# Expert-tile phase: per-expert views of the split weights on TensorE, and the bf16 copy of the transposed hidden rows moved between engines

A Trainium2 kernel in raw Bass, reviewed for correctness before it was run.

## The reference

~~~python
import numpy as np
import jax
import jax.numpy as jnp
def _softmax(x, axis=-1):
    return jax.nn.softmax(x, axis=axis)
def _gelu(x):
    return jax.nn.gelu(x, approximate=True)
def _silu(x):
    return jax.nn.silu(x)
def _sigmoid(x):
    return jax.nn.sigmoid(x)
def _layernorm(x, axis=-1, eps=1e-05):
    m = jnp.mean(x, axis=axis, keepdims=True)
    v = jnp.var(x, axis=axis, keepdims=True)
    return (x - m) / jnp.sqrt(v + eps)
def _scatter_add(tgt, idx, src, axis=0):
    return tgt.at[idx].add(src)
def _segment_sum(src, seg, n):
    return jax.ops.segment_sum(src, seg, n)
kernel_name = 'mk_seq_postln_d1_jaxref_r4_4de256'
def setup_inputs(seed: int=0):
    np.random.seed(seed)
    _w = jnp.asarray
    def _L0_attn_setup():
        import jax, jax.numpy as jnp
        import numpy as np
        HIDDEN = 256
        HEADS = 16
        key = jax.random.key(seed)
        ks = jax.random.split(key, 7)
        s = 1.0 / np.sqrt(HIDDEN)
        return {'x': jax.random.normal(ks[0], (4, 1024, HIDDEN), dtype=jnp.float32), 'Wq': jax.random.uniform(ks[1], (HIDDEN, HIDDEN), jnp.float32, -s, s), 'bq': jax.random.uniform(ks[2], (HIDDEN,), jnp.float32, -s, s), 'Wk': jax.random.uniform(ks[3], (HIDDEN, HIDDEN), jnp.float32, -s, s), 'bk': jax.random.uniform(ks[4], (HIDDEN,), jnp.float32, -s, s), 'Wv': jax.random.uniform(ks[5], (HIDDEN, HIDDEN), jnp.float32, -s, s), 'bv': jax.random.uniform(ks[6], (HIDDEN,), jnp.float32, -s, s)}
    _L0_attn_in = _L0_attn_setup()
    def _L0_ffn_setup():
        import jax, jax.numpy as jnp
        import numpy as np
        TOP_K = 2
        E = 8
        D = 256
        F = 512
        B, S = (2, 256)
        key = jax.random.key(seed)
        ks = jax.random.split(key, 8)
        sc = 0.02
        return {'x_bsD': jax.random.normal(ks[0], (B, S, D), dtype=jnp.float32), 'router_DE': jax.random.normal(ks[1], (D, E), dtype=jnp.float32) * sc, 'w_in_shared_FD': jax.random.normal(ks[2], (F, D), dtype=jnp.float32) * sc, 'w_out_shared_DF': jax.random.normal(ks[3], (D, F), dtype=jnp.float32) * sc, 'w_swiglu_FD': jax.random.normal(ks[4], (F, D), dtype=jnp.float32) * sc, 'w_in_eDF': jax.random.normal(ks[5], (E, D, F), dtype=jnp.float32) * sc, 'w_swiglu_eDF': jax.random.normal(ks[6], (E, D, F), dtype=jnp.float32) * sc, 'w_out_eFD': jax.random.normal(ks[7], (E, F, D), dtype=jnp.float32) * sc}
    _L0_ffn_in = _L0_ffn_setup()
    _d = {'L0_attn_x': _L0_attn_in['x'], 'L0_attn_Wq': _L0_attn_in['Wq'], 'L0_attn_bq': _L0_attn_in['bq'], 'L0_attn_Wk': _L0_attn_in['Wk'], 'L0_attn_bk': _L0_attn_in['bk'], 'L0_attn_Wv': _L0_attn_in['Wv'], 'L0_attn_bv': _L0_attn_in['bv'], 'L0_ffn_router_DE': _L0_ffn_in['router_DE'], 'L0_ffn_w_in_shared_FD': _L0_ffn_in['w_in_shared_FD'], 'L0_ffn_w_out_shared_DF': _L0_ffn_in['w_out_shared_DF'], 'L0_ffn_w_swiglu_FD': _L0_ffn_in['w_swiglu_FD'], 'L0_ffn_w_in_eDF': _L0_ffn_in['w_in_eDF'], 'L0_ffn_w_swiglu_eDF': _L0_ffn_in['w_swiglu_eDF'], 'L0_ffn_w_out_eFD': _L0_ffn_in['w_out_eFD']}
    _x0 = _d['L0_attn_x']
    _d['L0_attn_x'] = jax.random.normal(jax.random.fold_in(jax.random.key(seed), 1), (16, 512, 256), dtype=_x0.dtype)
    del _x0
    return _d
def reference(L0_attn_x, L0_attn_Wq, L0_attn_bq, L0_attn_Wk, L0_attn_bk, L0_attn_Wv, L0_attn_bv, L0_ffn_router_DE, L0_ffn_w_in_shared_FD, L0_ffn_w_out_shared_DF, L0_ffn_w_swiglu_FD, L0_ffn_w_in_eDF, L0_ffn_w_swiglu_eDF, L0_ffn_w_out_eFD):
    def _L0_attn_ref(x, Wq, bq, Wk, bk, Wv, bv):
        import jax, jax.numpy as jnp
        import numpy as np
        HIDDEN = 256
        HEADS = 16
        batch, len_, hidden = x.shape
        xh = x.reshape(batch, HEADS, len_ // HEADS, hidden)
        q = jnp.einsum('bhcd,ed->bhce', xh, Wq) + bq
        k = jnp.einsum('bhcd,ed->bhce', xh, Wk) + bk
        v = jnp.einsum('bhcd,ed->bhce', xh, Wv) + bv
        score = jax.nn.softmax(jnp.einsum('bhce,bhke->bhck', q, k), axis=-1)
        out = jnp.einsum('bhck,bhke->bhce', score, v)
        return out.reshape(batch, len_, hidden)
    def _L0_ffn_ref(x_bsD, router_DE, w_in_shared_FD, w_out_shared_DF, w_swiglu_FD, w_in_eDF, w_swiglu_eDF, w_out_eFD):
        import jax, jax.numpy as jnp
        import numpy as np
        TOP_K = 2
        E = 8
        D = 256
        F = 512
        B, S = (2, 256)
        b, s, d = x_bsD.shape
        x_aD = x_bsD.reshape(-1, d)
        a = x_aD.shape[0]
        scores_aE = x_aD @ router_DE
        topv_aK, topi_aK = jax.lax.top_k(scores_aE, TOP_K)
        masked_aE = jnp.full_like(scores_aE, -jnp.inf)
        masked_aE = masked_aE.at[jnp.arange(a)[:, None], topi_aK].set(topv_aK)
        gates_Ea = jax.nn.sigmoid(masked_aE.astype(jnp.float32)).astype(x_aD.dtype).T
        routed_in_EaD = x_aD[None, :, :] * gates_Ea[:, :, None]
        routed_in_EaD = jax.lax.stop_gradient(routed_in_EaD)
        mid_EaF = jnp.einsum('ead,edf->eaf', routed_in_EaD, w_in_eDF)
        sw_EaF = jnp.einsum('ead,edf->eaf', routed_in_EaD, w_swiglu_eDF)
        h_EaF = jax.nn.silu(mid_EaF) * sw_EaF
        out_EaD = jnp.einsum('eaf,efd->ead', h_EaF, w_out_eFD)
        shared_aF = jax.nn.silu(x_aD @ w_in_shared_FD.T) * (x_aD @ w_swiglu_FD.T)
        shared_out_aD = jax.lax.stop_gradient(shared_aF @ w_out_shared_DF.T)
        out_aD = shared_out_aD + jnp.sum(out_EaD, axis=0)
        return out_aD.reshape(b, s, d)
    x = L0_attn_x
    x = _layernorm(x + _L0_attn_ref(x, L0_attn_Wq, L0_attn_bq, L0_attn_Wk, L0_attn_bk, L0_attn_Wv, L0_attn_bv), axis=-1)
    x = _layernorm(x + _L0_ffn_ref(x, L0_ffn_router_DE, L0_ffn_w_in_shared_FD, L0_ffn_w_out_shared_DF, L0_ffn_w_swiglu_FD, L0_ffn_w_in_eDF, L0_ffn_w_swiglu_eDF, L0_ffn_w_out_eFD), axis=-1)
    return x
_drawn_inputs = setup_inputs
def setup_inputs(seed=0):
    import zlib
    import numpy as np
    out = dict(_drawn_inputs(seed))
    spreads = {}
    factors = {'L0_attn_bk': 64.0,
     'L0_ffn_router_DE': 5.506,
     'L0_ffn_w_in_eDF': 4.782,
     'L0_ffn_w_swiglu_eDF': 4.761,
     'L0_ffn_w_out_eFD': 4.756,
     'L0_ffn_w_in_shared_FD': 7.612,
     'L0_ffn_w_out_shared_DF': 7.51,
     'L0_ffn_w_swiglu_FD': 7.511}
    for name, (base, spread) in spreads.items():
        noise = np.random.default_rng([zlib.crc32(name.encode()), seed]).standard_normal(out[name].shape)
        drawn = base * np.exp(spread * noise) if base else spread * noise
        out[name] = jnp.asarray(drawn.astype(out[name].dtype))
    for name, factor in factors.items():
        out[name] = (out[name] * factor).astype(out[name].dtype)
    return out
~~~

## The kernel before

This version passed the check below.

Parts that the change does not touch are left out, as marked.

~~~python
from contextlib import ExitStack
import concourse.bass as bass
from concourse import mybir
from concourse.bass import IndirectOffsetOnAxis, ds
ALU = mybir.AluOpType
ACT = mybir.ActivationFunctionType
AX = mybir.AxisListType
F32 = mybir.dt.float32
F32R = mybir.dt.float32r
BF16 = mybir.dt.bfloat16
I32 = mybir.dt.int32
U32 = mybir.dt.uint32
P = 128
D = 256
DC = D // P
F = 512
FC = F // P
HALF = 3 * F
E = 8
TOP_K = 2
TOKENS = 16 * 512
BLOCK = 32
HALVES = 2 * E
NT = 4
GROUP = NT * P
GROUPS = TOKENS // GROUP
TILES = (TOP_K * TOKENS + E * (P - 1)) // P
QBLOCKS = TOKENS // P + 1
QROWS = QBLOCKS * P
ROW = D + E
RING = 4
TAIL = (TILES - 1) // RING * RING
EPS = 1e-5
OFF_BLOCK = -1e30
BIG = 3e38
RSQRT_MAGIC = 0x5F3759DF
NEWTON = 3
def at_least(eng, sem, n):
    if not isinstance(n, int) or n > 0:
        eng.wait_ge(sem, n)
def build(nc, x, wqT, wkT, wvT, bq, bk, bv, router, w_in_shT, w_sw_shT, w_out_shT, w_in, w_sw, w_out,
          ident, mask, tri, experts, out):
    with ExitStack() as ctx:
        ends = {}
        def sb(name, shape, dt=F32):
            a = ctx.enter_context(nc.sbuf_tensor(name, shape, dt))
# ... lines 47 to 53 left out
        def sem(name):
            return ctx.enter_context(nc.semaphore(name))
        bank = [ctx.enter_context(nc.psum_tensor(f"bank{i}", [P, 512], F32)) for i in range(8)]
# ... lines 57 to 137 left out
        h_hi = over("h_hi", "x_rows", [P, FC, P], 0)
        h_lo = over("h_lo", "x_rows", [P, FC, P], F)
        h_b = flat(pT[:, 0:2, :]).bitcast(BF16).rearrange("p (c k) -> p c k", c=FC)
        gate = [sb(f"gate{i}", [P, 1]) for i in range(2)]
        gate_j = sb("gate_j", [P, E])
# ... lines 143 to 145 left out
        queues = nc.dram_tensor("queues", [E * QROWS + P, ROW], F32, kind="Internal").ap()
        x1_dram = nc.dram_tensor("x1_dram", [TOKENS, D], F32, kind="Internal").ap()
        y_dram = nc.dram_tensor("y_dram", [TILES * P, D], F32, kind="Internal").ap()
# ... lines 149 to 153 left out
        wo_g = w_out.rearrange("e (h c p) d -> p (e h) c d", h=2, c=FC // 2)
        z1 = [rows[:, :, 0:D] for rows in x1row]
        free = flat(w_hi[:, :, :])
        z1_hi = free[:, 0:DC * GROUP].rearrange("p (k n) -> p k n", k=DC)
        z1_lo = free[:, DC * GROUP:2 * DC * GROUP].rearrange("p (k n) -> p k n", k=DC)
        h3_hi = free[:, 2048:2048 + FC * GROUP].rearrange("p (c n) -> p c n", c=FC)
        h3_lo = free[:, 4096:4096 + FC * GROUP].rearrange("p (c n) -> p c n", c=FC)
        rows_of = flat(w_lo[:, :, :]).bitcast(F32)
        h3 = [rows_of[:, 7168 + i * GROUP:7168 + (i + 1) * GROUP] for i in range(2)]
        act3 = [rows_of[:, 6144 + i * GROUP:6144 + (i + 1) * GROUP] for i in range(2)]
# ... lines 164 to 251 left out
        h_lo_ok = sem("h_lo_ok")
        h_b_ok = sem("h_b_ok")
        y_ps = sem("y_ps")
        y2_ok = sem("y2_ok")
# ... lines 256 to 275 left out
        def wait_apart(eng, sem_, n):
            n = n if isinstance(n, int) else eng.snap(n)
            eng.wait_ge(ident_in, 16)
            at_least(eng, sem_, n)
        def groups(eng, body, ahead):
            for g in range(ahead):
# ... lines 282 to 297 left out
        def _(sp):
            sp.dma_start(ident_sb[:, :], ident).then_inc(ident_in, 16)
            sp.dma_start(x_sb[0], x_g[0]).then_inc(x_in[0], 16)
            for i, src in enumerate((wqT, wkT, wvT)):
                sp.dma_start(w_raw[:, i * DC * D:(i + 1) * DC * D].rearrange("p (k e) -> p k e", k=DC),
                             src.rearrange("(k p) e -> p k e", p=P)).then_inc(attn_in[i], 16)
# ... lines 304 to 311 left out
            def phase1(g, par):
                if not (isinstance(g, int) and g < 2):
                    store_x1(g - 2, par)
                if not (isinstance(g, int) and g == 0):
                    if not (isinstance(g, int) and g + 1 == GROUPS):
                        sp.wait_ge(y_ok, g)
                        sp.dma_start(x_sb[1 - par], x_g[g + 1] if isinstance(g, int) else x_g[ds(g + 1, 1)].rearrange("a p t d -> p (a t) d"))\
                          .then_inc(x_in[1 - par], 16)
                    load_half(g - 1, w_raw)
            def load_half(g, raw):
                at_least(sp, w_lo_ok, g)
                for i, src in enumerate((wi_g, ws_g)):
                    sp.dma_start(raw[:, i * F:(i + 1) * F], src[:, ds(g, 1), :].rearrange("p a f -> p (a f)")).then_inc(expert_in, 16)
                sp.dma_start(raw[:, 2 * F:3 * F].rearrange("p (c d) -> p c d", d=D),
                             wo_g[:, ds(g, 1), :, :].rearrange("p a c d -> p (a c) d")).then_inc(expert_in, 16)
            def store_x1(g, par):
                sp.wait_ge(x1_act, g + 1)
                sp.wait_ge(x1_dve, g + 1)
                dst = x1_g[g] if isinstance(g, int) else x1_g[ds(g, 1)].rearrange("a p t d -> p (a t) d")
                sp.dma_start(dst, x1row[par][:, :, 0:D]).then_inc(x1_stored[par], 16)
            sp.wait_ge(qkv_lo_ok, 3)
            phase1(0, 0)
# ... lines 334 to 346 left out
            for e in range(E):
                end = sp.value_load(end_i[0:1, e:e + 1], min_val=e * QROWS, max_val=e * QROWS + TOKENS)
                sp.dma_start(queues[ds(end, P), :], zero_row[:, :]).then_inc(padded, 16)
            for s in range(2):
                sp.wait_ge(scattered[s], 16 * TOP_K * NT * GROUPS // 2)
# ... lines 352 to 356 left out
            def load_xs(t, r):
                if not (isinstance(t, int) and t < RING):
                    sp.wait_ge(xsT_ps, t - RING + 1)
                    sp.wait_ge(gate_ok, t - RING + 1)
                b = sp.value_load(tile_bi[0:1, ds(t, 1)], min_val=0, max_val=E * QBLOCKS)
                sp.dma_start(xs[r], queues[ds(b * P, P), :]).then_inc(xs_in[r], 16)
            def store_y(t, r):
                sp.wait_ge(y2_ok, t + 1)
                sp.dma_start(y_dram[ds(t * P, P), :], y2[r]).then_inc(y_stored[r], 16)
            for t in range(RING):
                load_xs(t, t)
# ... lines 368 to 376 left out
            def z_load(g, par):
                if not isinstance(g, int) or g >= 2:
                    sp.wait_ge(z1T_ps, g - 1)
                    sp.wait_ge(za_ok, g - 1)
                src = x1_g[g] if isinstance(g, int) else x1_g[ds(g, 1)].rearrange("a p t d -> p (a t) d")
                sp.dma_start(z1[par], src).then_inc(z1_in[par], 16)
            def z_store(g):
                sp.wait_ge(o_ok, g + 1)
                dst = out_g[g] if isinstance(g, int) else out_g[ds(g, 1)].rearrange("a p t d -> p (a t) d")
                sp.dma_start(dst, o_sb[:, :, :]).then_inc(o_stored, 16)
            def phase3(g, par):
                z_load(g, par)
# ... lines 389 to 404 left out
        def _(pool):
# ... lines 406 to 416 left out
            def split_expert(g, raw=w_raw):
                pool.wait_ge(w_hi_ok, g + 1)
                pool.tensor_tensor(w_lo[:, ds(g, 1), :].rearrange("p a n -> p (a n)"), raw[:, :],
                                   f32(w_hi[:, ds(g, 1), :].rearrange("p a n -> p (a n)")), ALU.subtract).then_inc(w_lo_ok, 1)
            def add_bias(g, par):
                pool.wait_ge(xT_ps, g * DC + DC)
# ... lines 423 to 435 left out
            n = 0
            for m, src in enumerate((w_in_shT, w_sw_shT, w_out_shT)):
                k = src.shape[0] // P
                for half in range(2):
                    c = slice(half * k // 2, (half + 1) * k // 2)
                    rows = shared_raw.rearrange("p (k n) -> p k n", k=k // 2)
                    if n > 0:
                        pool.wait_ge(shared_lo_ok, n)
                    pool.dma_start(rows,
                                   src.rearrange("(h k p) n -> h p k n", h=2, p=P)[half]).then_inc(shared_in, 16)
                    n += 1
                    pool.wait_ge(shared_in, 16 * n)
                    pool.tensor_copy(shared_hi[m][:, c, :], rows).then_inc(shared_hi_ok, 1)
                    pool.wait_ge(shared_hi_ok, n)
                    pool.tensor_tensor(shared_lo[m][:, c, :], rows, f32(shared_hi[m][:, c, :]), ALU.subtract).then_inc(shared_lo_ok, 1)
            for r in range(RING):
                pool.wait_ge(y_stored[r], 16 * len(range(r, TILES, RING)))
            def gather(g, par):
                pool.wait_ge(zc_ok, g + 1)
                pool.tensor_copy(group_slots[par][:, :], yslot_i[:, ds(g * (TOP_K * NT), TOP_K * NT)]).then_inc(slots_here, 1)
                wait_apart(pool, slots_here, g + 1)
                for j in range(TOP_K * NT):
# ... lines 458 to 474 left out
        def _(pe):
            def chunk_transposes(rows, dst, k):
                for t in range(NT):
                    mm = pe.transpose(dst[:, t * P:(t + 1) * P], rows[:, t, k * P:(k + 1) * P], ident_sb[:, :])
                return mm
            def project(w, dst, c, sig, w_ready):
                if w_ready:
                    pe.wait_ge(qkv_lo_ok, w + 1)
                for n, (wp, rows) in enumerate(((w_qkv_hi, xT_hi), (w_qkv_lo, xT_hi), (w_qkv_hi, xT_lo))):
                    for k in range(DC):
                        mm = pe.matmul(dst[:, :], wp[:, w * DC + k, c * P:(c + 1) * P], rows[:, k, :],
                                       start=(n == 0 and k == 0), stop=(n == 2 and k == DC - 1))
                mm.then_inc(sig, 1)
# ... lines 488 to 526 left out
            def stage(g, par, prev, more):
# ... lines 528 to 532 left out
                pe.wait_ge(x_lo_ok, g + 1)
                at_least(pe, v_ok, g)
                project(0, bank[3], 0, q_ps, not prev)
                if prev:
# ... lines 537 to 547 left out
                for t in range(NT):
                    for n, (rows, w) in enumerate(((xT_hi, w_qkv_hi), (xT_hi, w_qkv_lo), (xT_lo, w_qkv_hi))):
                        for k in range(DC):
                            mm = pe.matmul(bank[3 + t // 2][:, (t % 2) * D:(t % 2 + 1) * D], rows[:, k, t * P:(t + 1) * P],
                                           w[:, 2 * DC + k, :], start=(n == 0 and k == 0), stop=(n == 2 and k == DC - 1))
                mm.then_inc(v_ps, 1)
                pe.wait_ge(k_ok, g + 1)
                at_least(pe, pT_ok, g)
                for t in range(NT):
                    for k in range(DC):
                        c = slice(t * P, (t + 1) * P)
                        mm = pe.matmul(bank[2][:, c], qT[:, k, c], kT[:, k, c], start=(k == 0), stop=(k == DC - 1))
                mm.then_inc(s_ps, 1)
                if more:
                    x_T(g + 1, 1 - par, 0)
                if prev:
                    x1_T(g - 1, 1 - par)
                if more:
                    x_T(g + 1, 1 - par, 1)
            def x_T(g, par, k):
                pe.wait_ge(x_in[par], (g - par) * 8 + 16)
                chunk_transposes(x_sb[par], bank[k], k).then_inc(xT_ps, 1)
            pe.wait_ge(ident_in, 16)
            x_T(0, 0, 0)
            x_T(0, 0, 1)
            stages(pe, stage)
            last = GROUPS - 1
            logits(last - 1)
            probs_T(last)
            probs_v(last)
            ranks(last - 1)
            x1_T(last, last % 2)
            logits(last)
            ranks(last)
            pe.wait_ge(count_ok, GROUPS)
            pe.wait_ge(place_ok, GROUPS)
            pe.wait_ge(w_lo_ok, GROUPS)
            pe.wait_ge(tables_ok, 1)
            def xs_T(t, r):
                pe.wait_ge(xs_in[r], 16 * (t // RING + 1) if isinstance(t, int) else (t - r) * (16 // RING) + 16)
                at_least(pe, xs_lo_ok, t)
                for k in range(DC):
                    mm = pe.transpose(bank[0][:, k * P:(k + 1) * P], xs[r][:, k * P:(k + 1) * P], ident_sb[:, :])
                mm.then_inc(xsT_ps, 1)
            def hidden(t, r, first, dst, e, sig, free):
                at_least(pe, free, t)
                for n, (rows, w) in enumerate(((xs_hi, w_hi), (xs_lo, w_hi), (xs_b, w_lo))):
                    for k in range(DC):
                        mm = pe.matmul(dst[:, :], rows[r % 2][:, k, :],
                                       w[:, ds(e * 2 + k, 1), first:first + F].rearrange("p a f -> p (a f)"),
                                       start=(n == 0 and k == 0), stop=(n == 2 and k == DC - 1))
                mm.then_inc(sig, 1)
            def h_T(t):
                pe.wait_ge(h_ok, t + 1)
                at_least(pe, h_lo_ok, t)
                for c in range(FC):
                    mm = pe.transpose(bank[3][:, c * P:(c + 1) * P], h2[:, c * P:(c + 1) * P], ident_sb[:, :])
                mm.then_inc(hT_ps, 1)
            def tile_out(t, r, e):
                pe.wait_ge(h_hi_ok, t + 1)
                if not isinstance(t, int) or t >= 2:
                    pe.wait_ge(y2_ok, t - 1)
                for n, (rows, w) in enumerate(((h_hi, w_hi), (h_lo, w_hi), (h_b, w_lo))):
                    if n > 0:
                        pe.wait_ge((h_lo_ok, h_b_ok)[n - 1], t + 1)
                    for c in range(FC):
                        first = 2 * F + (c % 2) * D
                        mm = pe.matmul(bank[4 + r % 2][:, 0:D], rows[:, c, :],
                                       w[:, ds(e * 2 + c // 2, 1), first:first + D].rearrange("p a f -> p (a f)"),
                                       start=(n == 0 and c == 0), stop=(n == 2 and c == FC - 1))
                mm.then_inc(y_ps, 1)
            def experts_of(t):
                both = pe.value_load(tile_ei[0:1, ds(t, 1)], min_val=0, max_val=E * E - 1)
                return ((both >> (E.bit_length() - 1)).with_bounds(min_val=0, max_val=E - 1),
                        (both & (E - 1)).with_bounds(min_val=0, max_val=E - 1))
            def tile(t, r, e, e_prev, prev, ahead):
                if prev:
                    h_T(t - 1)
                if e is None:
                    e_prev, e = experts_of(t)
                hidden(t, r, F, bank[2], e, sw_ps, h_ok)
                e_next = experts_of(t + 1)[1] if ahead > 0 else None
                if prev:
                    tile_out(t - 1, (r - 1) % RING, e_prev)
                if ahead > 1:
                    xs_T(t + 2, (r + 2) % RING)
                if ahead > 0:
                    hidden_in(t + 1, (r + 1) % RING, e_next)
                return e, e_next
            def hidden_in(t, r, e):
                pe.wait_ge(xs_lo_ok, t + 1)
                hidden(t, r, 0, bank[1], e, mid_ps, act_ok)
            def tiles(first, n, prev, left):
                e = e_prev = None
                for r in range(n):
                    e_prev, e = tile(first + r, r, e, e_prev, prev or r > 0, left + n - 1 - r)
            xs_T(0, 0)
            xs_T(1, 1)
            hidden_in(0, 0, experts_of(0)[1])
            tiles(0, RING, False, 2)
            with pe.Fori(1, TAIL // RING) as i:
                tiles(i * RING, RING, True, 2)
            tiles(TAIL, TILES - TAIL, True, 0)
            h_T(TILES - 1)
            tile_out(TILES - 1, (TILES - 1) % RING, experts_of(TILES - 1)[1])
            def z1_T(g, par):
                pe.wait_ge(z1_in[par], (g - par) * 8 + 16)
                at_least(pe, z1_lo_ok, g)
                for k in range(DC):
                    mm = chunk_transposes(z1[par], bank[k], k)
                mm.then_inc(z1T_ps, 1)
            def shared_out(g):
                at_least(pe, za_ok, g)
                for half in range(2):
                    for c in range(FC):
                        if half == 0:
                            pe.wait_ge(h3_lo_ok, g * FC + (c + 1))
                        for t in (half, 2 + half):
                            for n, (rows, w) in enumerate(((h3_hi, shared_hi), (h3_hi, shared_lo), (h3_lo, shared_hi))):
                                mm = pe.matmul(bank[6 + t // 2][:, half * D:(half + 1) * D], rows[:, c, t * P:(t + 1) * P],
                                               w[2][:, c, :], start=(c == 0 and n == 0), stop=(c == FC - 1 and n == 2))
                mm.then_inc(o_ps, 1)
            def shared_hidden(g):
                pe.wait_ge(z1_lo_ok, g + 1)
                for c in range(FC):
                    for m, b, sig, free in ((0, 2, mid3_ps, act3_ok), (1, 4, sw3_ps, h3_ok)):
                        if not isinstance(g, int) or g * FC + c >= 2:
                            pe.wait_ge(free, g * FC + (c - 1))
                        for n, (w, rows) in enumerate(((shared_hi, z1_hi), (shared_lo, z1_hi), (shared_hi, z1_lo))):
                            for k in range(DC):
                                mm = pe.matmul(bank[b + c % 2][:, :], w[m][:, k, c * P:(c + 1) * P], rows[:, k, :],
                                               start=(n == 0 and k == 0), stop=(n == 2 and k == DC - 1))
                        mm.then_inc(sig, 1)
# ... lines 681 to 691 left out
        def _(act):
            def probs(g):
                act.wait_ge(s_ok, g + 1)
                at_least(act, pT_ps, g)
                at_least(act, rinv_ok, g)
                for t in range(NT):
                    a = act.activation(p_sb[:, t, :], s_sb[:, t, :], ACT.Exp, bias=nmax[:, t:t + 1], scale=-1.0,
                                       accum_out=rsum[:, t:t + 1])
                a.then_inc(p_ok, 1)
            def probs_T(g):
                act.wait_ge(pT_ps, g + 1)
                at_least(act, pv_ps, g * 2)
                act.activation(pT[:, :, :].rearrange("p t k -> p (t k)"), bank[2][:, :], ACT.Copy).then_inc(pT_ok, 1)
            def x1_T(g):
                act.wait_ge(x1T_ps, g + 1)
                act.activation(x1T[:, 0, :], bank[5][:, :], ACT.Copy).then_inc(x1T_act, 1)
            def gate_exp(g):
                act.wait_ge(logit_ok, g + 1)
                at_least(act, en1_ok, g)
                act.activation(en[:, :, :], logit[:, :, :], ACT.Exp, scale=-1.0).then_inc(en_ok, 1)
            def split_expert(g, raw=w_raw):
                act.wait_ge(expert_in, g * 48 + 48)
                act.activation(w_hi[:, ds(g, 1), :].rearrange("p a n -> p (a n)"), raw[:, :], ACT.Copy).then_inc(w_hi_ok, 1)
            def norm_apply1(g, par):
                act.wait_ge(shift_ok[0], g + 1)
# ... lines 717 to 720 left out
            def x_hi(g, k):
                act.wait_ge(xT_ps, g * DC + (k + 1))
                act.activation(xT_hi[:, k, :], bank[k][:, :], ACT.Copy).then_inc(x_hi_ok, 1)
            def stage(g, par, prev, more):
                if prev:
# ... lines 726 to 738 left out
                    a = act.activation(kT[:, c, :], bank[c][:, :], ACT.Identity, bias=bk_sb[:, c:c + 1])
                a.then_inc(k_ok, 1)
                act.wait_ge(v_ps, g + 1)
                for c in range(2):
                    a = act.activation(v_sb[:, 2 * c:2 * c + 2, :].rearrange("p t e -> p (t e)"), bank[3 + c][:, :], ACT.Copy)
                a.then_inc(v_ok, 1)
                if prev:
                    norm_apply1(g - 1, 1 - par)
                if more:
                    x_hi(g + 1, 0)
                if prev:
                    x1_T(g - 1)
                if more:
                    x_hi(g + 1, 1)
            for i in range(3):
                c = slice(i * DC * D, (i + 1) * DC * D)
                act.wait_ge(attn_in[i], 16)
                act.activation(flat(w_qkv_hi[:, :, :])[:, c], w_raw[:, c], ACT.Copy).then_inc(qkv_hi_ok, 1)
            x_hi(0, 0)
            x_hi(0, 1)
            act.wait_ge(const_in, 16 * 7)
            stages(act, stage)
            last = GROUPS - 1
            probs(last)
            probs_T(last)
            gate_exp(last - 1)
            split_expert(last - 1)
            norm_apply1(last, 1)
            x1_T(last)
            gate_exp(last)
            split_expert(last, w_raw_last)
            def rows_hi(t, r):
                act.wait_ge(xsT_ps, t + 1)
                act.activation(xs_hi[r % 2][:, :, :].rearrange("p k c -> p (k c)"), bank[0][:, 0:D], ACT.Copy).then_inc(xs_hi_ok, 1)
            def silu(t, r):
                act.wait_ge(mid_ps, t + 1)
                act.wait_ge(gate_ok, t + 1)
                at_least(act, h_ok, t)
                act.activation(act2, bank[1][:, :], ACT.Silu, scale=gate[r % 2][:, 0:1]).then_inc(act_ok, 1)
            def hidden_hi(t, r):
                act.wait_ge(hT_ps, t + 1)
                act.activation(h_hi[:, :, :].rearrange("p c k -> p (c k)"), bank[3][:, :], ACT.Copy).then_inc(h_hi_ok, 1)
            def copy_out(t, r):
                act.wait_ge(y_ps, t + 1)
                if not isinstance(t, int) or t >= RING:
                    act.wait_ge(y_stored[r], (t - r) * (16 // RING))
                act.activation(y2[r], bank[4 + r % 2][:, 0:D], ACT.Copy).then_inc(y2_ok, 1)
            def tile(t, r, prev, ahead):
                if ahead:
                    rows_hi(t + 1, (r + 1) % RING)
                silu(t, r)
                if prev:
                    hidden_hi(t - 1, (r - 1) % RING)
                    copy_out(t - 1, (r - 1) % RING)
            rows_hi(0, 0)
            for t in range(RING):
                tile(t, t, t > 0, True)
            with act.Fori(1, TAIL // RING) as i:
                for r in range(RING):
                    tile(i * RING + r, r, True, True)
            for t in range(TAIL, TILES):
                tile(t, t % RING, True, t < TILES - 1)
            hidden_hi(TILES - 1, (TILES - 1) % RING)
            copy_out(TILES - 1, (TILES - 1) % RING)
            def shared_act(g):
                act.wait_ge(z1T_ps, g + 1)
                for k in range(DC):
                    a = act.activation(z1_hi[:, k, :], bank[k][:, :], ACT.Copy)
                a.then_inc(z1_hi_ok, 1)
                if not (isinstance(g, int) and g < 2):
                    norm_apply(g - 2)
                for c in range(FC):
                    act.wait_ge(mid3_ps, g * FC + (c + 1))
                    if not isinstance(g, int) or g * FC + c >= 2:
                        act.wait_ge(h3_ok, g * FC + (c - 1))
                    act.activation(act3[c % 2], bank[2 + c % 2][:, :], ACT.Silu).then_inc(act3_ok, 1)
                    if c > 0:
                        shared_h_hi(g, c - 1)
                shared_h_hi(g, FC - 1)
            def shared_h_hi(g, c):
                act.wait_ge(h3_ok, g * FC + (c + 1))
                act.activation(h3_hi[:, c, :], h3[c % 2], ACT.Copy).then_inc(h3_hi_ok, 1)
            def norm_apply(g):
                act.wait_ge(shift_ok[1], g + 1)
                at_least(act, o_stored, g * 16)
                for t in range(NT):
                    a = act.activation(o_sb[:, t, :], z_sb[:, t, :], ACT.Identity, bias=shift[:, t:t + 1], scale=rs[:, t:t + 1])
# ... lines 826 to 833 left out
        def _(dve):
# ... lines 835 to 899 left out
            def choose(g, par):
                dve.wait_ge(logit_ps, g + 1)
                at_least(dve, en_ok, g)
                dve.tensor_copy(logit[:, :, :].rearrange("p t e -> p (t e)"), bank[7][:, 0:NT * E]).then_inc(logit_ok, 1)
                wait_apart(dve, logit_ok, g + 1)
# ... lines 905 to 913 left out
                dve.wait_ge(topf_ok, g + 1)
                sel_g = sel[:, ds(g, 1), :, :].rearrange("p a j e -> p (a j) e")
                dve.tensor_tensor(sel_g,
                                  exp_sb[:, 0, :].unsqueeze(1).to_broadcast([P, TOP_K * NT, E]),
                                  topf[:, :, :].rearrange("p k t -> p (k t)").unsqueeze(2).to_broadcast([P, TOP_K * NT, E]),
                                  ALU.is_equal).then_inc(sel_ok, 1)
                dve.wait_ge(sel_ok, g + 1)
                at_least(dve, rank_ps, g)
                dve.tensor_tensor(chosen[:, :, :], sel_g[:, 0:NT, :], sel_g[:, NT:2 * NT, :], ALU.add).then_inc(chosen_ok, 1)
            def gates(g, par):
# ... lines 924 to 927 left out
            def place_rows(g, par):
                dve.wait_ge(rank_ps, g + 1)
                at_least(dve, place2_ok, g)
                dve.tensor_tensor(place[:, :, :], bank[7][:, 64:64 + NT * E].rearrange("p (t e) -> p t e", t=NT),
                                  count[:, :].unsqueeze(1).to_broadcast([P, NT, E]), ALU.add).then_inc(place_ok, 1)
                dve.wait_ge(place_ok, g + 1)
                dve.tensor_tensor(count[:, :], bank[7][:, 128:128 + E], count[:, :], ALU.add).then_inc(count_ok, 1)
                sel_g = sel[:, ds(g, 1), :, :].rearrange("p a j e -> p (a j) e")
                for k in range(TOP_K):
                    i = dve.tensor_tensor(place2[:, k, :, :], sel_g[:, k * NT:(k + 1) * NT, :], place[:, :, :], ALU.mult)
                i.then_inc(place2_ok, 1)
                dve.wait_ge(place2_ok, g + 1)
                slot_g = slot_f[:, ds(g, 1), :].rearrange("p a j -> p (a j)")
                dve.tensor_reduce(slot_g, place2[:, :, :, :].rearrange("p k t e -> p (k t) e"), AX.X, ALU.add)\
                   .then_inc(slotf_ok, 1)
# ... lines 943 to 946 left out
            def scores(g):
                wait_apart(dve, s_ps, g + 1)
                at_least(dve, pT_ps, g)
                for t in range(NT):
                    i = dve.tensor_tensor_reduce(s_sb[:, t, :], bank[2][:, t * P:(t + 1) * P], mask_sb[:, :], -1.0, BIG,
# ... lines 952 to 1005 left out
            ends = end[n]
            step(dve.tensor_tensor(base_d[:, :], ends, hop[:, :], ALU.subtract))
            step(dve.scalar_tensor_tensor(out=base_d[:, :], in0=base_d[:, :], scalar=float(P), in1=exp_sb[:, 1, :],
                                          op0=ALU.mult, op1=ALU.subtract))
            step(dve.memset(past[:, :, 0], 1.0))
            step(dve.tensor_tensor(past[:, :, 1:E + 1], tile_no[:, :].unsqueeze(2).to_broadcast([P, TILES, E]),
                                   ends.unsqueeze(1).to_broadcast([P, TILES, E]), ALU.is_ge))
            step(dve.tensor_reduce(tile_e, past[0:1, :, 1:E + 1], AX.X, ALU.add))
            step(dve.tensor_scalar(tile_e, tile_e, float(E - 1), None, ALU.min))
            step(dve.tensor_copy(tile_ei[:, 0:1], tile_e[:, 0:1]))
            step(dve.scalar_tensor_tensor(out=tile_ei[:, 1:TILES], in0=tile_e[:, 0:TILES - 1], scalar=float(E),
                                          in1=tile_e[:, 1:TILES], op0=ALU.mult, op1=ALU.add))
            step(dve.tensor_scalar(hop[:, :], hop[:, :], -1.0, float(QBLOCKS), ALU.mult, ALU.add))
            step(dve.tensor_tensor(walk[0:1, :, :], past[0:1, :, 1:E + 1],
                                   hop[0:1, :].unsqueeze(1).to_broadcast([1, TILES, E]), ALU.mult))
            step(dve.tensor_reduce(tile_b, walk[0:1, :, :], AX.X, ALU.add))
            step(dve.tensor_tensor(tile_b, tile_b, tile_no[0:1, :], ALU.add))
            dve.tensor_scalar(tile_bi, tile_b, float(E * QBLOCKS), None, ALU.min).then_inc(tables_ok, 1)
            step(dve.tensor_tensor(onehot, past[:, :, 0:E], past[:, :, 1:E + 1], ALU.subtract))
            step(dve.tensor_tensor(ysel[:, :, :], sel[:, :, :, :].rearrange("p g j e -> p (g j) e"),
                                   base_d[:, :].unsqueeze(1).to_broadcast([P, GROUPS * TOP_K * NT, E]), ALU.mult))
            yslot = s_sb[:, 0, :]
            step(dve.tensor_reduce(yslot, ysel[:, :, :], AX.X, ALU.add))
            dve.tensor_tensor(yslot_i, yslot,
                              slot_f[:, :, :].rearrange("p g j -> p (g j)"), ALU.add).then_inc(yslot_ok, 1)
            def gate_of(t, r):
                dve.wait_ge(xs_in[r], 16 * (t // RING + 1) if isinstance(t, int) else (t - r) * (16 // RING) + 16)
                at_least(dve, gate_ok, t)
                dve.tensor_tensor(gate_j[:, :], xs[r][:, D:ROW], onehot[:, ds(t, 1), :].rearrange("p a e -> p (a e)"),
                                  ALU.mult).then_inc(gatej_ok, 1)
                dve.wait_ge(gatej_ok, t + 1)
                dve.tensor_reduce(gate[r % 2][:, 0:1], gate_j[:, :], AX.X, ALU.add).then_inc(gate_ok, 1)
            def rows_lo(t, r):
                dve.wait_ge(xs_hi_ok, t + 1)
                dve.tensor_tensor(xs_lo[r % 2][:, :, :].rearrange("p k c -> p (k c)"), bank[0][:, 0:D],
                                  f32(xs_hi[r % 2][:, :, :].rearrange("p k c -> p (k c)")), ALU.subtract)
                dve.tensor_copy(xs_b[r % 2][:, :, :].rearrange("p k c -> p (k c)"),
                                f32(xs_hi[r % 2][:, :, :].rearrange("p k c -> p (k c)"))).then_inc(xs_lo_ok, 1)
            def hidden_lo(t, r):
                dve.wait_ge(h_hi_ok, t + 1)
                dve.tensor_tensor(h_lo[:, :, :].rearrange("p c k -> p (c k)"), bank[3][:, :],
                                  f32(h_hi[:, :, :].rearrange("p c k -> p (c k)")), ALU.subtract).then_inc(h_lo_ok, 1)
                dve.tensor_copy(h_b.rearrange("p c k -> p (c k)"),
                                f32(h_hi[:, :, :].rearrange("p c k -> p (c k)"))).then_inc(h_b_ok, 1)
            def product(t, r):
                dve.wait_ge(act_ok, t + 1)
                dve.wait_ge(sw_ps, t + 1)
                dve.wait_ge(gate_ok, t + 1)
                at_least(dve, hT_ps, t)
                dve.scalar_tensor_tensor(out=h2, in0=bank[2][:, :], scalar=gate[r % 2][:, 0:1],
                                         in1=act2, op0=ALU.mult, op1=ALU.mult).then_inc(h_ok, 1)
            def tile(t, r, prev, ahead):
                if ahead:
                    gate_of(t + 1, (r + 1) % RING)
                    rows_lo(t + 1, (r + 1) % RING)
                if prev:
                    hidden_lo(t - 1, (r - 1) % RING)
                product(t, r)
            gate_of(0, 0)
            rows_lo(0, 0)
            for t in range(RING):
                tile(t, t, t > 0, True)
            with dve.Fori(1, TAIL // RING) as i:
                for r in range(RING):
                    tile(i * RING + r, r, True, True)
            for t in range(TAIL, TILES):
                tile(t, t % RING, True, t < TILES - 1)
            hidden_lo(TILES - 1, (TILES - 1) % RING)
            def add_shared(g, par):
                dve.wait_ge(o_ps, g + 1)
                dve.wait_ge(z1_in[par], (g - par) * 8 + 16)
                at_least(dve, o_ok, g)
                for c in range(2):
                    i = dve.tensor_tensor(z_sb[:, 2 * c:2 * c + 2, :], bank[6 + c][:, :].rearrange("p (t d) -> p t d", t=2),
                                          z1[par][:, 2 * c:2 * c + 2, :], ALU.add)
                i.then_inc(za_ok, 1)
            def add_experts(g, par):
                dve.wait_ge(za_ok, g + 1)
                dve.wait_ge(pair_ok, g + 1)
                dve.tensor_tensor(z_sb[:, :, :], z_sb[:, :, :], yg[par][:, 0:NT, :], ALU.add).then_inc(zc_ok, 1)
            def stats_of_sum(g):
                dve.wait_ge(zc_ok, g + 3)
                norm_stats(1, g + 1, z_sb)
            def z1_lo_of(g):
                dve.wait_ge(z1_hi_ok, g + 1)
                for k in range(DC):
# ... lines 1092 to 1126 left out
OUT_SHAPE = (16, 512, 256)
def kernel(L0_attn_x, L0_attn_Wq, L0_attn_bq, L0_attn_Wk, L0_attn_bk, L0_attn_Wv, L0_attn_bv, L0_ffn_router_DE,
# ... lines 1129 to 1147 left out
    for name, a in feeds.items():
        a = np.ascontiguousarray(a)
        arrays[f"in_{name}"] = a
        args[name] = nc.dram_tensor(f"in_{name}", a.shape, mybir.dt.from_np(a.dtype), kind="ExternalInput").ap()
    args["out"] = nc.dram_tensor("out_0", OUT_SHAPE, F32, kind="ExternalOutput").ap()
# ... lines 1153 to 1155 left out
~~~

## The change

The change lightens two engines in the expert-tile loop. TensorE now indexes the split weights through per-expert views, `w_hi_e` and `w_lo_e`, so the only dynamic index is `ds(e, 1)` and the half becomes a static column offset. VectorE no longer makes the bf16 copy `h_b`. ScalarE makes it straight from the transpose in `bank[3]`, right after `h_hi`, and `h_T` waits on `h_b_ok` before it overwrites that bank.

~~~diff
--- before.py
+++ after.py
@@ -590,33 +590,35 @@
                     mm = pe.transpose(bank[0][:, k * P:(k + 1) * P], xs[r][:, k * P:(k + 1) * P], ident_sb[:, :])
                 mm.then_inc(xsT_ps, 1)
             def hidden(t, r, first, dst, e, sig, free):
                 at_least(pe, free, t)
-                for n, (rows, w) in enumerate(((xs_hi, w_hi), (xs_lo, w_hi), (xs_b, w_lo))):
+                for n, (rows, w) in enumerate(((xs_hi, w_hi_e), (xs_lo, w_hi_e), (xs_b, w_lo_e))):
                     for k in range(DC):
-                        mm = pe.matmul(dst[:, :], rows[r % 2][:, k, :],
-                                       w[:, ds(e * 2 + k, 1), first:first + F].rearrange("p a f -> p (a f)"),
+                        c = k * HALF + first
+                        mm = pe.matmul(dst[:, :], rows[r % 2][:, k, :], w[:, ds(e, 1), c:c + F].rearrange("p a f -> p (a f)"),
                                        start=(n == 0 and k == 0), stop=(n == 2 and k == DC - 1))
                 mm.then_inc(sig, 1)
             def h_T(t):
                 pe.wait_ge(h_ok, t + 1)
                 at_least(pe, h_lo_ok, t)
+                at_least(pe, h_b_ok, t)
                 for c in range(FC):
                     mm = pe.transpose(bank[3][:, c * P:(c + 1) * P], h2[:, c * P:(c + 1) * P], ident_sb[:, :])
                 mm.then_inc(hT_ps, 1)
             def tile_out(t, r, e):
                 pe.wait_ge(h_hi_ok, t + 1)
                 if not isinstance(t, int) or t >= 2:
                     pe.wait_ge(y2_ok, t - 1)
-                for n, (rows, w) in enumerate(((h_hi, w_hi), (h_lo, w_hi), (h_b, w_lo))):
+                for n, (rows, w) in enumerate(((h_hi, w_hi_e), (h_lo, w_hi_e), (h_b, w_lo_e))):
                     if n > 0:
                         pe.wait_ge((h_lo_ok, h_b_ok)[n - 1], t + 1)
                     for c in range(FC):
-                        first = 2 * F + (c % 2) * D
+                        first = c // 2 * HALF + 2 * F + (c % 2) * D
                         mm = pe.matmul(bank[4 + r % 2][:, 0:D], rows[:, c, :],
-                                       w[:, ds(e * 2 + c // 2, 1), first:first + D].rearrange("p a f -> p (a f)"),
+                                       w[:, ds(e, 1), first:first + D].rearrange("p a f -> p (a f)"),
                                        start=(n == 0 and c == 0), stop=(n == 2 and c == FC - 1))
                 mm.then_inc(y_ps, 1)
+            w_hi_e, w_lo_e = (w[:, :, :].rearrange("p (e h) n -> p e (h n)", h=2) for w in (w_hi, w_lo))
             def experts_of(t):
                 both = pe.value_load(tile_ei[0:1, ds(t, 1)], min_val=0, max_val=E * E - 1)
                 return ((both >> (E.bit_length() - 1)).with_bounds(min_val=0, max_val=E - 1),
                         (both & (E - 1)).with_bounds(min_val=0, max_val=E - 1))
@@ -777,8 +779,9 @@
                 act.activation(act2, bank[1][:, :], ACT.Silu, scale=gate[r % 2][:, 0:1]).then_inc(act_ok, 1)
             def hidden_hi(t, r):
                 act.wait_ge(hT_ps, t + 1)
                 act.activation(h_hi[:, :, :].rearrange("p c k -> p (c k)"), bank[3][:, :], ACT.Copy).then_inc(h_hi_ok, 1)
+                act.activation(h_b.rearrange("p c k -> p (c k)"), bank[3][:, :], ACT.Copy).then_inc(h_b_ok, 1)
             def copy_out(t, r):
                 act.wait_ge(y_ps, t + 1)
                 if not isinstance(t, int) or t >= RING:
                     act.wait_ge(y_stored[r], (t - r) * (16 // RING))
@@ -1044,10 +1047,8 @@
             def hidden_lo(t, r):
                 dve.wait_ge(h_hi_ok, t + 1)
                 dve.tensor_tensor(h_lo[:, :, :].rearrange("p c k -> p (c k)"), bank[3][:, :],
                                   f32(h_hi[:, :, :].rearrange("p c k -> p (c k)")), ALU.subtract).then_inc(h_lo_ok, 1)
-                dve.tensor_copy(h_b.rearrange("p c k -> p (c k)"),
-                                f32(h_hi[:, :, :].rearrange("p c k -> p (c k)"))).then_inc(h_b_ok, 1)
             def product(t, r):
                 dve.wait_ge(act_ok, t + 1)
                 dve.wait_ge(sw_ps, t + 1)
                 dve.wait_ge(gate_ok, t + 1)
~~~

## The check

The check is the build for the chip, then a run in the instruction-level simulator with its race detector on. The run must end, and the outputs must be finite and agree with the reference within bounds. The ways it can end:

A. it passes
B. a data race: two accesses to the same memory (SBUF, PSUM or DRAM) that nothing orders, a PSUM bank conflict among them
C. a semaphore race: a wait that different increments can meet, or an increment or clear that is not ordered with a wait and can change what the wait sees
D. deadlock or hang: instructions wait on each other for ever, whether the build finds the cycle, the simulator stops, or the run times out
E. NaN or inf turns up in an output or on the way
F. wrong values: finite, but they differ from the reference by more than the check allows
G. a read of memory that was never written or still holds another tile's data, or an access out of bounds
H. the build refuses the kernel: no space, an operand or instruction that the hardware rules do not allow, or a check of the builder such as low-precision accumulation
I. the chip stops the program with an error

## The review, before the run

**bank[3], readers against readers (highest risk).** PE writes the bank in `h_T(t)`. ACT now reads it twice in `hidden_hi(t)`. The first copy, to `h_hi`, ends with `.then_inc(h_hi_ok, 1)`. The second is `act.activation(h_b..., bank[3][:, :], ACT.Copy).then_inc(h_b_ok, 1)`.

DVE reads the same bank in `hidden_lo(t)`, where `tensor_tensor(h_lo, bank[3], h_hi, subtract)` sits behind only `dve.wait_ge(h_hi_ok, t + 1)`. That semaphore rises when the first ACT copy completes, which is also when the second ACT copy can start. No wait places the `h_b` read before or after the DVE read.

Both reads cover 512 fp32 columns on 128 partitions, so they share one whole bank in all four quadrants. By the ScalarE and VectorE rates, each takes over 500 ns. DVE has only `gate_of(t + 1)` and `rows_lo(t + 1)` ahead of the subtract, so it is probably already waiting at `h_hi_ok`. Overlap is then expected on nearly every tile.

The Trainium skill's "PSUM — Partial Sum Buffer" states that two engines on one bank and quadrant at once collide even when both only read. The error is raised and the readers can get wrong data.

The old code avoided this. ACT read the bank once, DVE read it after `h_hi_ok`, and the `h_b` copy took its input from `h_hi` in SBUF. The other visible hi/lo pairs keep ACT and DVE apart on a bank in the same way: `rows_hi`/`rows_lo` through `xs_hi_ok`, and `shared_act`/`z1_lo_of` through `z1_hi_ok`.

**bank[3], write after read.** `h_T(t)` waits for `h_lo_ok` ≥ t and now `h_b_ok` ≥ t, so both readers of tile t-1 have finished. In phase 3, `bank[2 + c % 2]` is written after `tile_out(TILES - 1)`, which waited for both semaphores at TILES. Safe.

**h_b buffer.** ACT writes it, and PE reads it in the third pass of `tile_out(t)` behind `h_b_ok` ≥ t+1. ACT overwrites it only after `hT_ps` ≥ t+2. That comes from `h_T(t+1)`, which PE issues after `tile_out(t)`. Its first use over `pT` follows PE's last `probs_v` through the same in-order queue. Safe.

**h_hi and h_lo.** ACT rewrites `h_hi` only after the next `hT_ps`, which PE reaches after `h_lo_ok` and `tile_out`. The new `h_b` copy reads PSUM rather than `h_hi`, so there is no unsynchronised ACT read after an ACT write.

**Counts.** `h_b_ok` has one producer and one increment per tile, TILES in all. Waits ask for t in `h_T` and t+1 in `tile_out`. For t = 0, `at_least` skips the wait. No second increment can meet either wait.

**Deadlock.** The added `h_T` wait asks for a value that `tile_out(t-1)` already required earlier on PE. ACT gained no wait and DVE lost work. No cycle.

**Weight views.** `w_hi` is [128, 16, 1536]. `p (e h) n -> p e (h n)` gives [128, 8, 3072], with adjacent halves contiguous. In `hidden`, `k * HALF + first` reaches the same element as half `e * 2 + k` did. In `tile_out`, c = 3 gives 1536 + 1024 + 256 = 2816, and 256 columns end at 3072, in bounds. The views are assigned before any function that uses them is called.

**Dtypes and numerics.** `h_b` and `w_lo` still pair in the third pass. ACT writes bf16 to SBUF, so the 4-byte rule for PSUM writes does not apply. Rounding straight from fp32 instead of from `h_hi` changes only a small correction term.

The least trusted place is the second activation in `hidden_hi` beside the subtract in `hidden_lo`. The remaining doubt is whether the race detector treats two reads of one bank as a conflict.

A 27%, B 65%, C 1%, D 1%, E 1%, F 2%, G 1%, H 1%, I 1%.

Forecast: B.

## The result

The version failed with a data race.

~~~text
PsumBankConflict: PSUM bank conflict (core 0): DVE READ(bank3) and the earlier Activation READ(bank3) both use PSUM bank 3, partitions 0-31, and nothing orders them: the earlier instruction is Activation instruction #298 and engine DVE is only synchronized with Activation instructions through #297. Two engines may not access one 2048-byte PSUM bank within the same 32-partition quadrant at the same time, reads included and whether or not their bytes overlap (here partitions 0-127 on Activation and 0-127 on DVE): the bank is one single-ported RAM per partition and the hardware does not arbitrate. On trn2 the NEFF runs to completion and NRT reports TRAINIUM_NC_ERROR_TYPE_PSUM_COLLISION (NRT_EXEC_COMPLETED_WITH_ERR, code 1004), a colliding read can return corrupted data and a colliding Activation or DVE write is mostly dropped; measured for every pairing of a PE write, an Activation read or write and a DVE read or write in one block, clean across quadrants and across banks. Order the two with a semaphore wait, or put them on different banks. (neuron-cc's scheduler fences such pairs, in a pass concourse does not run; Tile serializes the accesses to each PSUM bank.)
Prior Instruction I-4082 : ACT Activation out=[dt.bfloat16@pT_set:[[1024, 128], [1, 512]]] in=[dt.float32@bank3_set:[[512, 128], [1, 512]], 0, 1, 0] func=ActivationFunctionType.Copy  update:S[h_b_ok]++1
Current Instruction I-5132 : DVE TensorTensor wait:S[h_hi_ok]>=1 out=[dt.float32r@h_lo_52_set:[[512, 128], [1, 512]]] in=[dt.float32@bank3_set:[[512, 128], [1, 512]], dt.float32@h_hi_51_set:[[512, 128], [1, 512]]] op=AluOpType.subtract  update:S[h_lo_ok]++1
~~~

## The repair

A later version passed the same check. Against the failing version:

~~~diff
--- before.py
+++ after.py
@@ -594,19 +594,18 @@
                 for n, (rows, w) in enumerate(((xs_hi, w_hi_e), (xs_lo, w_hi_e), (xs_b, w_lo_e))):
                     for k in range(DC):
                         c = k * HALF + first
                         mm = pe.matmul(dst[:, :], rows[r % 2][:, k, :], w[:, ds(e, 1), c:c + F].rearrange("p a f -> p (a f)"),
                                        start=(n == 0 and k == 0), stop=(n == 2 and k == DC - 1))
                 mm.then_inc(sig, 1)
             def h_T(t):
                 pe.wait_ge(h_ok, t + 1)
                 at_least(pe, h_lo_ok, t)
-                at_least(pe, h_b_ok, t)
                 for c in range(FC):
                     mm = pe.transpose(bank[3][:, c * P:(c + 1) * P], h2[:, c * P:(c + 1) * P], ident_sb[:, :])
                 mm.then_inc(hT_ps, 1)
             def tile_out(t, r, e):
                 pe.wait_ge(h_hi_ok, t + 1)
                 if not isinstance(t, int) or t >= 2:
                     pe.wait_ge(y2_ok, t - 1)
                 for n, (rows, w) in enumerate(((h_hi, w_hi_e), (h_lo, w_hi_e), (h_b, w_lo_e))):
                     if n > 0:
@@ -774,19 +773,21 @@
                 act.activation(xs_hi[r % 2][:, :, :].rearrange("p k c -> p (k c)"), bank[0][:, 0:D], ACT.Copy).then_inc(xs_hi_ok, 1)
             def silu(t, r):
                 act.wait_ge(mid_ps, t + 1)
                 act.wait_ge(gate_ok, t + 1)
                 at_least(act, h_ok, t)
                 act.activation(act2, bank[1][:, :], ACT.Silu, scale=gate[r % 2][:, 0:1]).then_inc(act_ok, 1)
             def hidden_hi(t, r):
                 act.wait_ge(hT_ps, t + 1)
                 act.activation(h_hi[:, :, :].rearrange("p c k -> p (c k)"), bank[3][:, :], ACT.Copy).then_inc(h_hi_ok, 1)
-                act.activation(h_b.rearrange("p c k -> p (c k)"), bank[3][:, :], ACT.Copy).then_inc(h_b_ok, 1)
+                act.wait_ge(h_hi_ok, t + 1)
+                act.activation(h_b.rearrange("p c k -> p (c k)"), f32(h_hi[:, :, :].rearrange("p c k -> p (c k)")),
+                               ACT.Copy).then_inc(h_b_ok, 1)
             def copy_out(t, r):
                 act.wait_ge(y_ps, t + 1)
                 if not isinstance(t, int) or t >= RING:
                     act.wait_ge(y_stored[r], (t - r) * (16 // RING))
                 act.activation(y2[r], bank[4 + r % 2][:, 0:D], ACT.Copy).then_inc(y2_ok, 1)
             def tile(t, r, prev, ahead):
                 if ahead:
                     rows_hi(t + 1, (r + 1) % RING)
                 silu(t, r)
~~~

## Which parts matter

Each of these was run through the same check:

- only the part of the repair at lines 603 to 603 (from `at_least(pe, h_b_ok, t)`) of the failing version: failed with a data race, as before
- only the part of the repair at lines 783 to 783 (from `act.activation(h_b.rearrange("p c k -> p (c k)"), bank[3][:, :], ACT.C`) of the failing version: passed the check

## Why

The fault is two readers of `bank[3]` on two engines with nothing to order them.

The change gave ACT a second PSUM read in `hidden_hi`. The first copy fills `h_hi` from `bank[3]` and ends with `.then_inc(h_hi_ok, 1)`. The added line, `act.activation(h_b.rearrange("p c k -> p (c k)"), bank[3][:, :], ACT.Copy)`, then reads the same bank and increments only `h_b_ok`.

DVE's `hidden_lo(t)` starts behind `dve.wait_ge(h_hi_ok, t + 1)`. Its subtract reads `bank[3]` too, and it never waits on `h_b_ok`. So `h_hi_ok` covers the first ACT copy and not the second.

The message says this directly. DVE is synchronised with ACT through #297, while the conflicting read is #298, the bf16 copy that updates `h_b_ok`. The DVE instruction waits for `h_hi_ok` ≥ 1. `hidden_lo` waits for t + 1, so this is t = 0, the first expert tile. DVE calls it from `tile(1, 1, ...)`, the first call with `prev` true. Both operands span 128 partitions and 512 fp32 columns, which is the whole bank in every quadrant.

The order the old kernel relied on was: PE writes the bank, ACT reads it once, `h_hi_ok` rises, DVE reads it. The bf16 copy ran on DVE after the subtract and took its input from `h_hi` in SBUF. Moving the copy to ACT was harmless in itself. Taking its input from PSUM after the handover increment broke the order.

The line of the repair that matters is the replacement of that activation. ACT now waits with `act.wait_ge(h_hi_ok, t + 1)` and copies `f32(h_hi...)` into `h_b`. ACT's only read of the bank in a tile is then the one that `h_hi_ok` reports complete, and DVE's read follows it. This part alone passed. It is a cure: the conflicting access is gone, not hidden. The wait inside it orders ACT's read of `h_hi` after ACT's own write of it.

Removing `at_least(pe, h_b_ok, t)` from `h_T` has nothing to do with the fault; alone it failed as before. That line orders PE against the readers, not the readers against each other. It was also redundant: PE issues `tile_out(t - 1)` before `h_T(t)`, and its third pass already waits for `h_b_ok` ≥ t.

The weight views `w_hi_e` and `w_lo_e` stay in the repaired version, which passed, so they are cleared.

The runs leave some things open. The replacement was not tried without its `wait_ge`. Nor was the other order, keeping the PSUM source and making `hidden_lo` wait for `h_b_ok` ≥ t + 1 (not run). That would also order the two reads, but it would put the second ACT copy in front of the subtract. The check stopped at the first conflict, so no run shows what values the failing version would have produced.

## On a chip

Yes: the Trainium skill's "PSUM — Partial Sum Buffer" reports a ScalarE read against a VectorE read on one bank and quadrant as a measured collision, with error 1004 and mostly wrong data in the readers. Here DVE's read may start once the `h_hi` copy completes, and the second ACT copy is queued right behind that copy with no wait, so overlap is likely on most tiles, and either `h_b` or `h_lo` could be corrupted. The failing version itself was not run on a chip.

## The review in hindsight

The review was right, and it named both instructions in the tool's message. The deciding step was to ask what `h_hi_ok` covers: it "rises when the first ACT copy completes, which is also when the second ACT copy can start". It then treated two reads of one bank as a conflict instead of passing over them because neither writes.

The doubt it kept, "whether the race detector treats two reads of one bank as a conflict", is settled by the message, which says "reads included and whether or not their bytes overlap".

Its other findings agree with the runs. It noted that the new wait in `h_T` asks for a value `tile_out(t-1)` had already required, and removing that wait alone changed nothing. It cleared the weight views, which the passing version keeps. Two small slips do not touch the verdict. The Trainium skill's "ScalarE: Activation LUTs" has back-to-back ACTIVATEs overlap by about 93 ns, so the second copy can start slightly before the first completes. And what DVE runs just ahead of `hidden_lo(t)` is `gate_of(t + 2)` and `rows_lo(t + 2)`, not those of t + 1.

## What to carry to other kernels

When an instruction that reads a PSUM bank is added after the one that carries the handover increment, check every engine that waits on that increment. The semaphore does not vouch for later reads by the same engine.

Count reads as accesses: two engines reading one bank and quadrant need an order, just as a read and a write do. When moving a copy to another engine, check its source as well: which engines touch that memory, and what orders them. Here taking it from SBUF again, behind a wait on its producer, passed the check.
